# A change to a kernel

A Trainium2 kernel in Tile for eight cores. Each change is traced through the code before it is run; then its result is given, and at the end why.

## The inputs

From the reference program:

~~~python
kernel_name = 'mk_perceiver_d1_seqx_r4_82156e'
~~~

The reference program's inputs, by name, type and shape, before any split over the cores:

~~~text
x: bfloat16 [64, 32, 256]
ctx_1024: bfloat16 [64, 257, 256]
L0_xattn_Wk: bfloat16 [256, 256]
L0_xattn_Wv: bfloat16 [256, 256]
L0_xattn_bv: bfloat16 [256]
L0_xattn_Wq: bfloat16 [256, 256]
L0_xattn_bq: bfloat16 [256]
L0_xattn_Wo: bfloat16 [256, 256]
L0_xattn_bo: bfloat16 [256]
L0_attn_w_qkv: bfloat16 [256, 3072]
L0_attn_w_gate: bfloat16 [256, 1024]
L0_attn_w_out: bfloat16 [1024, 256]
L0_ffn_gate_w: bfloat16 [8, 256]
L0_ffn_w1: bfloat16 [8, 1024, 256]
L0_ffn_w2: bfloat16 [8, 256, 1024]
L0_ffn_w3: bfloat16 [8, 1024, 256]
~~~

## The kernel

This version passes the check below.

~~~python
import numpy as np
import ml_dtypes
from concourse import bass, mybir
from concourse.libnrt import PhysicalAddress
from concourse.replica_groups import get_dma_mask_from_physical, logical_to_physical_core_id
BF = mybir.dt.bfloat16
F32 = mybir.dt.float32
U32 = mybir.dt.uint32
I32 = mybir.dt.int32
ACT = mybir.ActivationFunctionType
OP = mybir.AluOpType
AX = mybir.AxisListType
GROUPS = [list(range(8))]
ALL = ("core_a", "core_b", "hbm")
EPS = 1e-5
CAP = 128
def input_shard_spec():
    return {
        "x": (ALL, None, None),
        "ctx_1024": (ALL, None, None),
    }
def _constants():
    p = np.arange(128)
    eye = (p[:, None] == p[None, :])
    batch_of = (p[:, None] // 32 == np.arange(4)[None, :])
    causal = (p[:, None] // 32 == p[None, :] // 32) & (p[:, None] <= p[None, :])
    before = p[:, None] < p[None, :]
    slots = np.broadcast_to(np.arange(1, 2 * CAP + 1)[None, :], (128, 2 * CAP))
    experts = np.broadcast_to(np.arange(8)[None, :], (128, 8))
    early = np.concatenate([eye, batch_of], axis=1)
    late = np.concatenate([causal, before, np.ones((128, 128)), slots, experts], axis=1)
    return early.astype(ml_dtypes.bfloat16), late.astype(ml_dtypes.bfloat16)
def kernel(tc, ins, outs):
    nc = tc.nc
    pe, dve, act, pool = nc.tensor, nc.vector, nc.scalar, nc.gpsimd
    out = outs[0]
    early_np, late_np = _constants()
    early_d = nc.inline_tensor(early_np, name="early_consts")
    late_d = nc.inline_tensor(late_np, name="late_consts")
    with tc.sbuf_pool(name="sb", bufs=1) as sb, \
            tc.sbuf_pool(name="wk", bufs=2) as wk, \
            tc.psum_pool(name="ps", bufs=7) as ps, \
            tc.psum_pool(name="pf", bufs=1) as pf, \
            tc.manual_schedule(engines={mybir.EngineType.PE, mybir.EngineType.Activation, mybir.EngineType.DVE}):
        def bank(name):
            return ps.tile([128, 512], F32, name=name, tag="mm")
        def tbank(name):
            return bank(name)[:].bitcast(BF)
        early = sb.tile([128, 132], BF, name="early")
        late = sb.tile([128, 3 * 128 + 2 * CAP + 8], BF, name="late")
        xin = sb.tile([128, 2, 256], BF, name="xin")
        wq = sb.tile([128, 2, 256], BF, name="wq")
        wk_ = sb.tile([128, 2, 256], BF, name="wkx")
        wv = sb.tile([128, 2, 256], BF, name="wv")
        wo = sb.tile([128, 2, 256], BF, name="wo")
        rows = sb.tile([1, 3, 256], BF, name="rows")
        ctx = [sb.tile([128, 4, 2, 256], BF, name=f"ctx{t}") for t in range(2)]
        cl = [sb.tile([4, 256], BF, name=f"cl{t}") for t in range(2)]
        gw = sb.tile([8, 256], BF, name="gw")
        wqkv = [sb.tile([128, 2, 1024], BF, name=f"wqkv{c}") for c in range(3)]
        wgate = sb.tile([128, 2, 1024], BF, name="wgate")
        wout = sb.tile([128, 8, 256], BF, name="wout")
        w1 = sb.tile([128, 8, 256], BF, name="w1")
        w3 = sb.tile([128, 8, 256], BF, name="w3")
        w2 = sb.tile([128, 2, 1024], BF, name="w2")
        def two(ap):
            return ap.rearrange("(a p) d -> p a d", p=128)
        ld = nc.sync.dma_start
        def load_ctx(b, q):
            q(out=ctx[b // 4][:, b % 4], in_=ins["ctx_1024"][b, 0:256, :].rearrange("(k p) d -> p k d", p=128))
        warm = sb.tile([128, 512], BF, name="warm")
        dve.memset(warm[:], 0.0)
        sc = act.dma_start
        ld(out=xin[:], in_=two(ins["x"][:].rearrange("b t d -> (b t) d")))
        sc(out=early[:], in_=early_d[:])
        load_ctx(0, ld)
        load_ctx(1, sc)
        ld(out=wq[:], in_=two(ins["L0_xattn_Wq"][:]))
        sc(out=wk_[:], in_=two(ins["L0_xattn_Wk"][:]))
        load_ctx(2, ld)
        load_ctx(3, sc)
        start_exp = sb.tile([128, 1], BF, name="start_exp")
        act.activation(start_exp[:], warm[:, 0:1], ACT.Exp)
        for j, nm in enumerate(("bq", "bv", "bo")):
            ld(out=rows[:, j, :], in_=ins["L0_xattn_" + nm][:].unsqueeze(0))
        for t in range(2):
            pool.dma_start(out=cl[t][:], in_=ins["ctx_1024"][4 * t:4 * t + 4, 256, :])
        ld(out=wo[:], in_=two(ins["L0_xattn_Wo"][:]))
        ld(out=wv[:], in_=two(ins["L0_xattn_Wv"][:]))
        ld(out=gw[:], in_=ins["L0_ffn_gate_w"][:])
        for b in range(4, 8):
            load_ctx(b, ld)
        for c in range(2):
            ld(out=wqkv[c][:], in_=two(ins["L0_attn_w_qkv"][:, 1024 * c:1024 * c + 1024]))
        ld(out=wqkv[2][:], in_=two(ins["L0_attn_w_qkv"][:, 2048:3072]))
        ld(out=wgate[:], in_=two(ins["L0_attn_w_gate"][:]))
        ld(out=late[:], in_=late_d[:])
        ld(out=wout[:], in_=two(ins["L0_attn_w_out"][:]))
        def load_expert(e, dsts):
            for dst, nm in zip(dsts, ("L0_ffn_w1", "L0_ffn_w3", "L0_ffn_w2")):
                ld(out=dst, in_=ins[nm][bass.ds(e, 1)].rearrange("o (a p) d -> p (o a) d", p=128))
        load_expert(nc.sync.partition_id(), (w1[:], w3[:], w2[:]))
        ident = early[:, 0:128]
        batch_of = early[:, 128:132]
        causal = late[:, 0:128]
        before = late[:, 128:256]
        ones = late[:, 256:384]
        slots = late[:, 384:384 + 2 * CAP]
        experts = late[:, 384 + 2 * CAP:]
        causal4 = causal.unsqueeze(1).to_broadcast([128, 4, 128])
        one_row = sb.tile([1, 128], BF, name="one_row")
        dve.memset(one_row[:], 1.0)
        neg_half = sb.tile([128, 1], F32, name="neg_half")
        dve.memset(neg_half[:], -0.5)
        vv = sb.tile([128, 2, 16, 65], BF, name="vv")
        dve.memset(vv[:, :, :, 64:65], 1.0)
        everys = [sb.tile([128, 8, 2, 128], BF, name=f"every{dh}") for dh in range(2)]
        identf = sb.tile([128, 128], F32, name="identf")
        filler = pf.tile([128, 512], F32, name="filler")
        def keep_warm(n):
            for i in range(n):
                pe.matmul(filler[:, 0:256], warm[:, 0:128], warm[:, 0:256], start=True, stop=True)
        def stats(src, tag):
            mv = sb.tile([128, 2], F32, name=f"mv_{tag}")
            rs = sb.tile([128, 1], F32, name=f"rs_{tag}")
            st = sb.tile([128, 6], F32, name=f"st_{tag}")
            dve.bn_stats(st[:], src)
            dve.bn_aggr(mv[:], st[:])
            dve.tensor_scalar(rs[:], mv[:, 1:2], EPS, None, op0=OP.add)
            pool.tensor_tensor(rs[:], rs[:], neg_half[:], op=OP.pow)
            return mv, rs
        def normalize(dst, src, mv, rs):
            dve.tensor_scalar(dst, src, mv[:, 0:1], rs[:], op0=OP.subtract, op1=OP.mult)
        def transpose_tok(src, dst, tag, copy):
            tb = tbank(f"tb_{tag}")
            for h in range(2):
                pe.transpose(tb[:, h * 128:h * 128 + 128], src[:, h * 128:h * 128 + 128], ident)
            copy(dst, tb[:, 0:256].rearrange("p (h t) -> p h t", h=2))
        amat = sb.tile([128, 2, 256], BF, name="amat")
        mmat = sb.tile([128, 2, 256], BF, name="mmat")
        woT = sb.tile([128, 2, 256], BF, name="woT")
        qb = sb.tile([128, 2], F32, name="qb")
        crow = sb.tile([1, 256], BF, name="crow")
        cb = sb.tile([128, 256], BF, name="cb")
        cols = sb.tile([128, 4], BF, name="cols")
        xc = sb.tile([128, 2, 256], F32, name="xc")
        x1 = sb.tile([128, 2, 256], F32, name="x1")
        x2 = sb.tile([128, 2, 256], F32, name="x2")
        ctxT = [sb.tile([128, 2, 4, 257], BF, name=f"ctxT{t}") for t in range(2)]
        xnT = [sb.tile([128, 2, 128], BF, name=f"xnT{t}") for t in range(2)]
        qT = [sb.tile([128, 2, 128], BF, name=f"qT{t}") for t in range(2)]
        pr = [sb.tile([128, 257], BF, name=f"pr{t}") for t in range(2)]
        pl = [sb.tile([128, 4], BF, name=f"pl{t}") for t in range(2)]
        sm = [sb.tile([128, 1], F32, name=f"sm{t}") for t in range(2)]
        rc = [sb.tile([128, 1], F32, name=f"rc{t}") for t in range(2)]
        pT = [sb.tile([128, 2, 128], BF, name=f"pT{t}") for t in range(2)]
        plT = [sb.tile([4, 128], BF, name=f"plT{t}") for t in range(2)]
        oT = [sb.tile([128, 2, 128], BF, name=f"oT{t}") for t in range(2)]
        def fold_qk():
            amat_ps = bank("amat_ps")
            for dh in range(2):
                for eh in range(2):
                    pe.matmul(amat_ps[:, dh * 256:dh * 256 + 256], wq[:, eh, dh * 128:dh * 128 + 128], wk_[:, eh, :], start=(eh == 0), stop=(eh == 1))
            act.copy(amat[:], amat_ps[:].rearrange("p (a d) -> p a d", a=2))
        def bias_cols(j):
            col_ps = bank(f"col_ps{j}")
            for eh in range(2):
                pe.matmul(col_ps[:, eh:eh + 1], rows[0:1, j, eh * 128:eh * 128 + 128], one_row[0:1, 0:1], start=True, stop=True)
            act.copy(cols[:, 2 * j:2 * j + 2], col_ps[:, 0:2])
        def fold_bq():
            qb_ps = bank("qb_ps")
            for dh in range(2):
                for eh in range(2):
                    pe.matmul(qb_ps[:, dh:dh + 1], wk_[:, eh, dh * 128:dh * 128 + 128], cols[:, eh:eh + 1], start=(eh == 0), stop=(eh == 1))
            act.copy(qb[:], qb_ps[:, 0:2])
        def transpose_wo():
            tb = tbank("woT")
            for eh in range(2):
                for fh in range(2):
                    pe.transpose(tb[:, eh * 256 + fh * 128:eh * 256 + fh * 128 + 128], wo[:, fh, eh * 128:eh * 128 + 128], ident)
            dve.tensor_copy(woT[:], tb[:, 0:512].rearrange("p (a d) -> p a d", a=2))
        def fold_vo():
            mmat_ps = bank("mmat_ps")
            for dh in range(2):
                for eh in range(2):
                    pe.matmul(mmat_ps[:, dh * 256:dh * 256 + 256], wv[:, eh, dh * 128:dh * 128 + 128], woT[:, eh, :], start=(eh == 0), stop=(eh == 1))
            act.copy(mmat[:], mmat_ps[:].rearrange("p (a d) -> p a d", a=2))
        def fold_bias():
            crow_ps = bank("crow_ps")
            for eh in range(2):
                pe.matmul(crow_ps[0:1, 0:256], cols[:, 2 + eh:3 + eh], woT[:, eh, :], start=(eh == 0), stop=False)
            pe.matmul(crow_ps[0:1, 0:256], one_row[0:1, 0:1], rows[0:1, 2, :], start=False, stop=True)
            act.copy(crow[:], crow_ps[0:1, 0:256])
        def bias_rows():
            cb_ps = bank("cb_ps")
            pe.matmul(cb_ps[:, 0:256], one_row[0:1, :], crow[:], start=True, stop=True)
            act.copy(cb[:], cb_ps[:, 0:256])
            for t in range(2):
                pool.tensor_tensor(xc[:, t], xin[:, t], cb[:], op=OP.add)
        def queries(t):
            q_ps = bank(f"q_ps{t}")
            for oh in range(2):
                for dh in range(2):
                    pe.matmul(q_ps[:, oh * 128:oh * 128 + 128], amat[:, dh, oh * 128:oh * 128 + 128], xnT[t][:, dh, :], start=(dh == 0), stop=(dh == 1))
            for oh in range(2):
                dve.tensor_scalar(qT[t][:, oh, :], q_ps[:, oh * 128:oh * 128 + 128], qb[:, oh:oh + 1], 1.0 / 16.0, op0=OP.add, op1=OP.mult)
        def last_keys():
            tb = tbank("clT")
            for t in range(2):
                for dh in range(2):
                    pe.transpose(tb[:, (t * 2 + dh) * 4:(t * 2 + dh) * 4 + 4], cl[t][:, dh * 128:dh * 128 + 128], ident[0:4, 0:4])
            for t in range(2):
                act.copy(ctxT[t][:, :, :, 256], tb[:, t * 8:t * 8 + 8].rearrange("p (h b) -> p h b", h=2))
        def context(t, b, eng):
            tb = tbank(f"ctxT{t}{b}")
            tv = tb[:, 0:512].rearrange("p (h k) -> p h k", h=2)
            for kt in range(2):
                for dh in range(2):
                    pe.transpose(tv[:, dh, kt * 128:kt * 128 + 128], ctx[t][:, b, kt, dh * 128:dh * 128 + 128], ident)
            eng(ctxT[t][:, :, b, 0:256], tv)
        def softmax(t):
            sp = bank(f"s_ps{t}")
            for b in range(4):
                for dh in range(2):
                    pe.matmul(sp[32 * b:32 * b + 32, 0:257], qT[t][:, dh, 32 * b:32 * b + 32], ctxT[t][:, dh, b, :], start=(dh == 0), stop=(dh == 1), tile_position=(0, 32 * b))
            nm = wk.tile([128, 1], F32, name=f"nm{t}", tag=f"nm{t}")
            dve.tensor_reduce(nm[:], sp[:, 0:257], axis=AX.X, op=OP.max, negate=True)
            act.activation(pr[t][:], sp[:, 0:257], ACT.Exp, bias=nm[:], scale=1.0, accum_out=sm[t][:])
        def last_probs(t):
            dve.tensor_tensor(pl[t][:], batch_of, pr[t][:, 256:257].to_broadcast([128, 4]), op=OP.mult)
            dve.reciprocal(rc[t][:], sm[t][:])
        def probs(t):
            tb = tbank(f"pT{t}")
            for kt in range(2):
                pe.transpose(tb[:, kt * 128:kt * 128 + 128], pr[t][:, kt * 128:kt * 128 + 128], ident)
            pe.transpose(tb[0:4, 256:384], pl[t][:], ident)
            dve.tensor_copy(pT[t][:], tb[:, 0:256].rearrange("p (k t) -> p k t", k=2))
            act.copy(plT[t][:], tb[0:4, 256:384])
        def gather(t):
            o_ps = bank(f"o_ps{t}")
            for dh in range(2):
                pe.matmul(o_ps[:, dh * 128:dh * 128 + 128], cl[t][:, dh * 128:dh * 128 + 128], plT[t][:], start=True, stop=False, skip_group_check=True)
                for b in range(4):
                    for kt in range(2):
                        pe.matmul(o_ps[:, dh * 128 + 32 * b:dh * 128 + 32 * b + 32], ctx[t][:, b, kt, dh * 128:dh * 128 + 128], pT[t][:, kt, 32 * b:32 * b + 32], start=False, stop=(kt == 1), skip_group_check=True)
            act.copy(oT[t][:], o_ps[:, 0:256].rearrange("p (h t) -> p h t", h=2))
        def project(t):
            a_ps = bank(f"a_ps{t}")
            for dh in range(2):
                pe.matmul(a_ps[:, 0:256], oT[t][:, dh, :], mmat[:, dh, :], start=(dh == 0), stop=(dh == 1))
            dve.scalar_tensor_tensor(x1[:, t], a_ps[:, 0:256], rc[t][:], xc[:, t], op0=OP.mult, op1=OP.add)
        gg = sb.tile([128, 2, 16, 64], BF, name="gg")
        xbT = [sb.tile([128, 2, 128], BF, name=f"xbT{t}") for t in range(2)]
        qk = [sb.tile([128, 8, 2, 128], BF, name=f"qk{t}") for t in range(2)]
        og = [sb.tile([128, 16, 64], BF, name=f"og{t}") for t in range(2)]
        ogT = [sb.tile([128, 8, 128], BF, name=f"ogT{t}") for t in range(2)]
        ams = {}
        exs = {}
        atss = {}
        def features(t, j2):
            f_ps = bank(f"f_ps{t}{j2}")
            for ji in range(2):
                j = 2 * j2 + ji
                for s in range(2):
                    for dh in range(2):
                        pe.matmul(f_ps[:, (2 * ji + s) * 128:(2 * ji + s) * 128 + 128], wqkv[s][:, dh, j * 128:j * 128 + 128], xbT[t][:, dh, :], start=(dh == 0), stop=(dh == 1))
            ex = wk.tile([128, 512], BF, name=f"ex{t}{j2}", tag="ex", bufs=4)
            act.activation(ex[:], f_ps[:], ACT.Exp)
            exs[t, j2] = ex, f_ps
        def clamp(t, j2, eng):
            ex, f_ps = exs[t, j2]
            eng.tensor_scalar(ex[:], ex[:], 1.0, None, op0=OP.min)
        def elu(t, j2):
            ex, f_ps = exs[t, j2]
            dve.scalar_tensor_tensor(qk[t][:, 2 * j2:2 * j2 + 2].rearrange("p j s t -> p (j s t)"), f_ps[:], 1.0, ex[:], op0=OP.add, op1=OP.max)
        def values(t, c):
            v_ps = bank(f"v_ps{t}{c}")
            for dh in range(2):
                pe.matmul(v_ps[:], xbT[t][:, dh, :], wqkv[2][:, dh, 512 * c:512 * c + 512], start=(dh == 0), stop=(dh == 1))
            act.copy(vv[:, t, 8 * c:8 * c + 8, 0:64], v_ps[:].rearrange("p (h d) -> p h d", h=8))
        def gates(t, c):
            g_ps = bank(f"g_ps{t}{c}")
            for dh in range(2):
                pe.matmul(g_ps[:], xbT[t][:, dh, :], wgate[:, dh, 512 * c:512 * c + 512], start=(dh == 0), stop=(dh == 1))
            act.activation(gg[:, t, 8 * c:8 * c + 8, :], g_ps[:].rearrange("p (h d) -> p h d", h=8), ACT.Tanh, scale=0.5)
        def scores(t, g):
            ats = [bank(f"at_ps{t}{g}{q}") for q in range(2)]
            for q in range(2):
                for i in range(4):
                    j = 4 * g + i
                    pe.matmul(ats[q][:, i * 128:i * 128 + 128], qk[t][64 * q:64 * q + 64, j, 1, :], qk[t][64 * q:64 * q + 64, j, 0, :], start=True, stop=True)
            atss[t, g] = ats
        def mask_scores(t, g):
            for q in range(2):
                am = wk.tile([128, 4, 128], BF, name=f"am{t}{g}{q}", tag=f"am{q}", bufs=2)
                dve.tensor_tensor(am[:], atss[t, g][q][:].rearrange("p (h t) -> p h t", h=4), causal4, op=OP.mult)
                ams[t, g, q] = am
        def mix(t, g):
            ogv = og[t][:].rearrange("p (g i q) d -> p g q i d", g=2, q=2)
            ggv = gg[:, t].rearrange("p (g i q) d -> p g q i d", g=2, q=2)
            nvs = []
            for q in range(2):
                n_ps = bank(f"n_ps{t}{g}{q}")
                nv = n_ps[:, 0:260].rearrange("p (h d) -> p h d", h=4)
                for i in range(4):
                    pe.matmul(nv[:, i, :], ams[t, g, q][:, i, :], vv[:, t, 8 * g + 2 * i + q, :], start=True, stop=True)
                nvs.append(nv)
            for q in range(2):
                nv = nvs[q]
                dn = wk.tile([128, 4], F32, name=f"dn{t}{g}{q}", tag="dn")
                dve.tensor_scalar(dn[:], nv[:, :, 64], 2.0, 2e-6, op0=OP.mult, op1=OP.add)
                og1 = wk.tile([128, 4, 64], BF, name=f"og1{t}{g}{q}", tag="og1")
                dve.scalar_tensor_tensor(og1[:], ggv[:, g, q], 1.0, nv[:, :, 0:64], op0=OP.add, op1=OP.mult)
                rd = wk.tile([128, 4], F32, name=f"rd{t}{g}{q}", tag="rd")
                dve.reciprocal(rd[:], dn[:])
                eng = dve if (t, g, q) == (1, 1, 1) else pool
                eng.tensor_tensor(ogv[:, g, q], og1[:], rd[:].unsqueeze(2).to_broadcast([128, 4, 64]), op=OP.mult)
        def flip(t, half):
            ogf = og[t][:].rearrange("p h d -> p (h d)")
            tb = tbank(f"ogT{t}{half}")
            for kt in range(4):
                pe.transpose(tb[:, kt * 128:kt * 128 + 128], ogf[:, (4 * half + kt) * 128:(4 * half + kt) * 128 + 128], ident)
            act.copy(ogT[t][:, 4 * half:4 * half + 4], tb[:, 0:512].rearrange("p (k t) -> p k t", k=4))
        y_ps = {}
        def output(t, half):
            if half == 0:
                y_ps[t] = bank(f"y_ps{t}")
            for kt in range(4 * half, 4 * half + 4):
                pe.matmul(y_ps[t][:, 0:256], ogT[t][:, kt, :], wout[:, kt, :], start=(kt == 0), stop=(kt == 7))
        def residual(t):
            dve.tensor_tensor(x2[:, t], x1[:, t], y_ps[t][:, 0:256], op=OP.add)
        gcT = sb.tile([128, 2, 8], F32, name="gcT")
        gcen = sb.tile([8, 256], F32, name="gcen")
        def centre_router():
            gsum = sb.tile([8, 1], F32, name="gsum")
            dve.tensor_reduce(gsum[:], gw[:], axis=AX.X, op=OP.add)
            dve.tensor_scalar(gsum[:], gsum[:], 1.0 / 256.0, None, op0=OP.mult)
            dve.tensor_scalar(gcen[:], gw[:], gsum[:], None, op0=OP.subtract)
        woutT = sb.tile([128, 2, 8, 128], BF, name="woutT")
        gch = sb.tile([128, 2, 16], BF, name="gch")
        wog = sb.tile([128, 2, 8, 8], BF, name="wog")
        wogf = sb.tile([128, 8, 8], F32, name="wogf")
        x1T = [sb.tile([128, 2, 128], F32, name=f"x1T{t}") for t in range(2)]
        def router_weights():
            g_ps = bank("gcT_ps")
            for dh in range(2):
                pe.transpose(g_ps[:, dh * 8:dh * 8 + 8], gcen[:, dh * 128:dh * 128 + 128], identf[0:8, 0:8])
            act.copy(gcT[:], g_ps[:, 0:16].rearrange("p (h e) -> p h e", h=2))
            dve.tensor_copy(gch[:, :, 0:8], gcT[:])
            dve.tensor_tensor(gch[:, :, 8:16], gcT[:], gch[:, :, 0:8], op=OP.subtract)
        def flip_wout(dh, eng):
            tb = tbank("woutT")
            for kt in range(8):
                pe.transpose(tb[:, kt * 128:kt * 128 + 128], wout[:, kt, dh * 128:dh * 128 + 128], ident)
            eng(woutT[:, dh], tb[:].rearrange("p (a b) -> p a b", a=8))
        def fold_router():
            r_ps = bank("wog_ps")
            rv = r_ps[:, 0:128].rearrange("p (k e) -> p k e", k=8)
            for kt in range(8):
                for dh in range(2):
                    pe.matmul(rv[:, kt, :], woutT[:, dh, kt, :], gch[:, dh, :], start=(dh == 0), stop=(dh == 1))
            act.copy(wogf[:], rv[:, :, 8:16])
            dve.tensor_tensor(wogf[:], wogf[:], rv[:, :, 0:8], op=OP.add)
            dve.tensor_copy(wog[:, 0], wogf[:])
            dve.tensor_tensor(wog[:, 1], wogf[:], wog[:, 0], op=OP.subtract)
        def flip_x1(t):
            xt_ps = bank(f"xt_ps{t}")
            for h in range(2):
                pe.transpose(xt_ps[:, h * 128:h * 128 + 128], x1[:, t, h * 128:h * 128 + 128], identf[:])
            act.copy(x1T[t][:], xt_ps[:, 0:256].rearrange("p (k t) -> p k t", k=2))
        m8 = sb.tile([128, 2, 8], F32, name="m8")
        i8 = sb.tile([128, 2, 8], U32, name="i8")
        oh = sb.tile([128, 2, 2, 8], F32, name="oh")
        mask = sb.tile([128, 2, 8], BF, name="mask")
        posm = sb.tile([128, 2, 8], F32, name="posm")
        xh = sb.tile([128, 2, 256], BF, name="xh")
        pick = sb.tile([128, 2, 8, CAP], BF, name="pick")
        cstats = {}
        sc_ps = {}
        def router_scores(t, half):
            if half == 0:
                sc_ps[t] = bank(f"sc_ps{t}")
                for h in range(2):
                    pe.matmul(sc_ps[t][:, 0:8], x1T[t][:, h, :], gcT[:, h, :], start=(h == 0), stop=False)
            for kt in range(4 * half, 4 * half + 4):
                for part in range(2):
                    pe.matmul(sc_ps[t][:, 0:8], ogT[t][:, kt, :], wog[:, part, kt, :], start=False, stop=(kt == 7 and part == 1))
        def router_top(t):
            dve.max(m8[:, t], sc_ps[t][:, 0:8])
            dve.max_index(i8[:, t], m8[:, t], sc_ps[t][:, 0:8])
            dve.tensor_tensor(oh[:, t], experts.unsqueeze(1).to_broadcast([128, 2, 8]), i8[:, t, 0:2].unsqueeze(2).to_broadcast([128, 2, 8]), op=OP.is_equal)
            dve.tensor_tensor(mask[:, t], oh[:, t, 0], oh[:, t, 1], op=OP.add)
        def router_slots(t):
            pos_ps = bank(f"pos_ps{t}")
            if t == 1:
                pe.matmul(pos_ps[:, 0:8], ones, mask[:, 0], start=True, stop=False)
            pe.matmul(pos_ps[:, 0:8], before, mask[:, t], start=(t == 0), stop=True)
            dve.scalar_tensor_tensor(posm[:, t], pos_ps[:, 0:8], 1.0, mask[:, t], op0=OP.add, op1=OP.mult)
        def router_rows(t):
            normalize(xh[:, t], x2[:, t], *cstats[t])
        def picks(t, h):
            dve.tensor_tensor(pick[:, t, :, 64 * h:64 * h + 64], slots[:, 64 * h:64 * h + 64].unsqueeze(1).to_broadcast([128, 8, 64]), posm[:, t].unsqueeze(2).to_broadcast([128, 8, 64]), op=OP.is_equal)
        w1T = sb.tile([128, 2, 8, 128], BF, name="w1T")
        w3T = sb.tile([128, 2, 8, 128], BF, name="w3T")
        w2T = sb.tile([128, 8, 256], BF, name="w2T")
        def flip_up(src, dst, dh):
            tb = tbank("wT")
            for ht in range(8):
                pe.transpose(tb[:, ht * 128:ht * 128 + 128], src[:, ht, dh * 128:dh * 128 + 128], ident)
            act.copy(dst[:, dh], tb[:].rearrange("p (a b) -> p a b", a=8))
        def flip_down(src, dst, dh):
            tb = tbank("w2T")
            for ht in range(8):
                pe.transpose(tb[:, ht * 128:ht * 128 + 128], src[:, dh, ht * 128:ht * 128 + 128], ident)
            act.copy(dst[:, :, dh * 128:dh * 128 + 128], tb[:].rearrange("p (a b) -> p a b", a=8))
        def up_weights(k, dh):
            flip_up(*((w1, w1T), (w3, w3T))[k], dh)
        def down_weights(dh):
            flip_down(w2, w2T, dh)
        keep_warm(17)
        ln = {}
        for t in range(2):
            ln[t] = stats(xin[:, t], f"a{t}")
        xn = [sb.tile([128, 256], BF, name=f"xn{t}") for t in range(2)]
        def ln_in(t):
            transpose_tok(xn[t], xnT[t][:], f"xn{t}", dve.tensor_copy)
        for t in range(2):
            normalize(xn[t][:], xin[:, t], *ln[t])
        xb = [sb.tile([128, 256], BF, name=f"xb{t}") for t in range(2)]
        def ln_mid(t):
            transpose_tok(xb[t], xbT[t][:], f"xb{t}", dve.tensor_copy)
        dc, ac = dve.tensor_copy, act.copy
        ln_in(0)
        context(0, 0, ac)
        context(0, 1, dc)
        fold_qk()
        ln_in(1)
        bias_cols(0)
        context(0, 2, dc)
        context(0, 3, ac)
        bias_cols(1)
        fold_bq()
        last_keys()
        queries(0)
        transpose_wo()
        queries(1)
        softmax(0)
        fold_bias()
        context(1, 0, dc)
        context(1, 1, ac)
        last_probs(0)
        bias_rows()
        context(1, 2, dc)
        probs(0)
        context(1, 3, dc)
        fold_vo()
        softmax(1)
        gather(0)
        dve.tensor_copy(identf[:], ident)
        last_probs(1)
        probs(1)
        project(0)
        ln[0] = stats(x1[:, 0], "b0")
        gather(1)
        keep_warm(8)
        centre_router()
        normalize(xb[0][:], x1[:, 0], *ln[0])
        router_weights()
        ln_mid(0)
        project(1)
        ln[1] = stats(x1[:, 1], "b1")
        features(0, 0)
        clamp(0, 0, dve)
        elu(0, 0)
        features(0, 1)
        values(0, 0)
        normalize(xb[1][:], x1[:, 1], *ln[1])
        clamp(0, 1, dve)
        elu(0, 1)
        ln_mid(1)
        features(0, 2)
        clamp(0, 2, pool)
        scores(0, 0)
        mask_scores(0, 0)
        features(0, 3)
        clamp(0, 3, dve)
        gates(0, 0)
        elu(0, 3)
        features(1, 0)
        elu(0, 2)
        clamp(1, 0, dve)
        mix(0, 0)
        elu(1, 0)
        features(1, 1)
        clamp(1, 1, pool)
        scores(0, 1)
        mask_scores(0, 1)
        flip_x1(0)
        values(0, 1)
        values(1, 0)
        gates(0, 1)
        features(1, 2)
        clamp(1, 2, dve)
        elu(1, 1)
        flip_wout(0, ac)
        mix(0, 1)
        scores(1, 0)
        elu(1, 2)
        mask_scores(1, 0)
        features(1, 3)
        clamp(1, 3, pool)
        flip(0, 0)
        gates(1, 0)
        flip_wout(1, ac)
        mix(1, 0)
        elu(1, 3)
        values(1, 1)
        flip(0, 1)
        scores(1, 1)
        fold_router()
        mask_scores(1, 1)
        gates(1, 1)
        output(0, 0)
        up_weights(0, 0)
        mix(1, 1)
        flip_x1(1)
        flip(1, 0)
        output(0, 1)
        router_scores(0, 0)
        router_scores(0, 1)
        router_top(0)
        residual(0)
        output(1, 0)
        flip(1, 1)
        router_scores(1, 0)
        router_slots(0)
        cstats[0] = stats(x2[:, 0], "c0")
        up_weights(0, 1)
        picks(0, 0)
        router_scores(1, 1)
        output(1, 1)
        router_top(1)
        residual(1)
        up_weights(1, 0)
        router_slots(1)
        cstats[1] = stats(x2[:, 1], "c1")
        router_rows(0)
        picks(1, 0)
        router_rows(1)
        up_weights(1, 1)
        recvs = []
        wt = sb.tile([128, 2, 4], F32, name="wt")
        comb = sb.tile([128, 2, 8], F32, name="comb")
        silu_ready = sb.tile([128, 1], F32, name="silu_ready")
        def dispatch(h):
            send = sb.tile([128, 8, 2, 64], BF, name=f"send{h}")
            recv = sb.tile([128, 8, 2, 64], BF, name=f"recv{h}")
            for dh in range(2):
                d_ps = bank(f"d_ps{h}{dh}")
                for t in range(2):
                    pe.matmul(d_ps[:], xh[:, t, dh * 128:dh * 128 + 128], pick[:, t, :, 64 * h:64 * h + 64], start=(t == 0), stop=(t == 1))
                eng = act.copy if dh == 0 else dve.tensor_copy
                eng(send[:, :, dh, :], d_ps[:].rearrange("p (e c) -> p e c", e=8))
            sendf = send[:].rearrange("p e h c -> p e (h c)")
            recvf = recv[:].rearrange("p e h c -> p e (h c)")
            with tc.collective(replica_groups=GROUPS, shared_outs=[recvf], sems=1, stream=f"disp{h}") as cc:
                inc = cc.remote_dma_broadcast_einops(recvf, sendf, remote_sem=cc.sems[0], rearrange="R p S f -> S p R f")
                cc.wait_inc(cc.sems[0], inc, acquire=[recvf])
            recvs.append(recv)
        dispatch(0)
        full_ps = bank("full_ps")
        for t in range(2):
            pe.matmul(full_ps[:, 0:8], ones, mask[:, t], start=(t == 0), stop=(t == 1))
        down_weights(0)
        dve.tensor_tensor(wt[:, :, 0], m8[:, :, 1], m8[:, :, 0], op=OP.subtract)
        for t in range(2):
            dve.tensor_tensor(wt[:, t, 0:1], wt[:, t, 0:1], cstats[t][1][:], op=OP.mult)
        act.activation(wt[:, :, 1], wt[:, :, 0], ACT.Exp)
        act.activation(silu_ready[:], wt[:, 0, 1:2], ACT.Silu)
        down_weights(1)
        fullest = sb.tile([128, 1], F32, name="fullest")
        dve.tensor_reduce(fullest[:], full_ps[:, 0:8], axis=AX.X, op=OP.max)
        fullest_i = sb.tile([128, 1], I32, name="fullest_i")
        dve.tensor_copy(fullest_i[:], fullest[:])
        picks(0, 1)
        picks(1, 1)
        dve.tensor_scalar(wt[:, :, 0], wt[:, :, 1], 1.0, None, op0=OP.add)
        dve.reciprocal(wt[:, :, 2], wt[:, :, 0])
        dve.tensor_tensor(wt[:, :, 3], wt[:, :, 2], wt[:, :, 1], op=OP.mult)
        dve.tensor_tensor(oh[:], oh[:], wt[:, :, 2:4].unsqueeze(3).to_broadcast([128, 2, 2, 8]), op=OP.mult)
        dve.tensor_tensor(comb[:], oh[:, :, 0], oh[:, :, 1], op=OP.add)
        used = nc.values_load(fullest_i[0:1, 0:1], engines=mybir.ALL_ENGINES, min_val=0, max_val=256)
        late_comb = sb.tile([128, 2, 8], F32, name="late_comb")
        xhT = sb.tile([128, 2, 2, 128], BF, name="xhT")
        late_sl = sb.tile([128, 256], BF, name="late_sl")
        raw1, raw3 = [w[:].rearrange("p a (b d) -> p (a b) d", b=4) for w in wqkv[0:2]]
        raw2 = wqkv[2][:]
        flat1 = wgate[:].rearrange("p a (b d) -> p a b d", b=8)
        flat3, flat2 = [c[:].rearrange("p b k d -> p (b k d)") for c in ctx]
        flat3 = flat3.rearrange("p (a b d) -> p a b d", a=2, b=8)
        flat2 = flat2.rearrange("p (a d) -> p a d", a=8)
        lateT = qk[0][:].rearrange("p j s t -> p j (s t)")
        with tc.If(used > CAP):
            dve.scalar_tensor_tensor(late_comb[:], posm[:], float(CAP) + 0.5, comb[:], op0=OP.is_gt, op1=OP.mult)
            for t in range(2):
                transpose_tok(xh[:, t], xhT[:, :, t, :], f"late{t}", dve.tensor_copy)
            with tc.For_i(0, 8) as e:
                load_expert(e, (raw1, raw3, raw2))
                for dh in range(2):
                    flip_up(raw1, flat1, dh)
                    flip_up(raw3, flat3, dh)
                    flip_down(raw2, flat2, dh)
                for ht in range(8):
                    h1 = bank(f"late_h1{ht}")
                    h3 = bank(f"late_h3{ht}")
                    for wT, hp in ((flat1, h1), (flat3, h3)):
                        for dh in range(2):
                            pe.matmul(hp[:, 0:256], wT[:, dh, ht, :], xhT[:, dh].rearrange("p t c -> p (t c)"), start=(dh == 0), stop=(dh == 1))
                    act.activation(late_sl[:], h1[:, 0:256], ACT.Silu)
                    dve.tensor_tensor(lateT[:, ht], late_sl[:], h3[:, 0:256], op=OP.mult)
                for t in range(2):
                    yp = bank(f"late_y{t}")
                    for ht in range(8):
                        pe.matmul(yp[:, 0:256], lateT[:, ht, t * 128:t * 128 + 128], flat2[:, ht, :], start=(ht == 0), stop=(ht == 7))
                    dve.scalar_tensor_tensor(x2[:, t], yp[:, 0:256], late_comb[:, t, bass.ds(e, 1)], x2[:, t], op0=OP.mult, op1=OP.add)
        pwT = sb.tile([CAP, 8, 2, 128], BF, name="pwT")
        pw = sb.tile([128, 2, 8, CAP], BF, name="pw")
        def weigh(t, g):
            dve.tensor_tensor(pw[:, t, 4 * g:4 * g + 4], pick[:, t, 4 * g:4 * g + 4], comb[:, t, 4 * g:4 * g + 4].unsqueeze(2).to_broadcast([128, 4, CAP]), op=OP.mult)
        def scatter_weights(t):
            tb = tbank(f"pwT{t}")
            for e in range(8):
                pe.transpose(tb[:, e * 128:e * 128 + 128], pw[:, t, e], ident)
            act.copy(pwT[:, :, t, :], tb[:].rearrange("p (e t) -> p e t", e=8))
        hT = sb.tile([128, 8, 8, CAP], BF, name="hT")
        for half in range(2):
            for ht in range(8):
                h1 = bank(f"h1{half}{ht}")
                h3 = bank(f"h3{half}{ht}")
                for wT, hp in ((w1T, h1), (w3T, h3)):
                    for dh in range(2):
                        pe.matmul(hp[:], wT[:, dh, ht, :], recvs[half][:, :, dh, :], start=(dh == 0), stop=(dh == 1))
                sl = wk.tile([128, 512], BF, name=f"sl{half}{ht}", tag="sl", bufs=3)
                act.activation(sl[:], h1[:], ACT.Silu)
                dve.tensor_tensor(hT[:, ht, :, 64 * half:64 * half + 64], sl[:].rearrange("p (r c) -> p r c", r=8), h3[:].rearrange("p (r c) -> p r c", r=8), op=OP.mult)
                if half == 0 and ht == 0:
                    dispatch(1)
                if half == 0 and ht in (2, 3, 4, 5):
                    weigh((ht - 2) // 2, ht % 2)
        scatter_weights(0)
        scatter_weights(1)
        yrecvs = []
        res = [sb.tile([128, 2, 128], BF, name=f"res{dh}") for dh in range(2)]
        def return_rows(dh, groups, between=None):
            ysend = sb.tile([CAP, 8, 128], BF, name=f"ysend{dh}")
            yrecv = sb.tile([CAP, 8, 128], BF, name=f"yrecv{dh}")
            yrecvs.append(yrecv)
            for i, (r0, r1) in enumerate(groups):
                yp = bank(f"yp{dh}{r0}")
                for r in range(r0, r1):
                    for ht in range(8):
                        pe.matmul(yp[:, (r - r0) * 128:(r - r0) * 128 + 128], hT[:, ht, r, :], w2T[:, ht, dh * 128:dh * 128 + 128], start=(ht == 0), stop=(ht == 7))
                eng = dve.tensor_copy if i == len(groups) - 1 else act.copy
                eng(ysend[:, r0:r1], yp[:, 0:(r1 - r0) * 128].rearrange("p (r d) -> p r d", d=128))
                if between and i == 0:
                    between()
            with tc.collective(replica_groups=GROUPS, shared_outs=[yrecv[:]], sems=1, stream=f"back{dh}") as cc:
                inc = cc.remote_dma_broadcast_einops(yrecv[:], ysend[:], remote_sem=cc.sems[0], rearrange="R p S f -> S p R f")
                cc.wait_inc(cc.sems[0], inc, acquire=[yrecv[:]])
        sums = {}
        def gather_rows(dh):
            for t in range(2):
                r_ps = bank(f"r_ps{t}{dh}")
                for e in range(8):
                    pe.matmul(r_ps[:, 0:128], pwT[:, e, t, :], yrecvs[dh][:, e, :], start=(e == 0), stop=(e == 7))
                sums[t, dh] = r_ps
        def add_rows(dh):
            for t in range(2):
                dve.tensor_tensor(res[dh][:, t, :], x2[:, t, dh * 128:dh * 128 + 128], sums[t, dh][:, 0:128], op=OP.add)
        ov = out[:].rearrange("b q d -> (b q) d").rearrange("(r t p) d -> p r t d", r=8, t=2)
        def publish(dh):
            with tc.collective(replica_groups=GROUPS, shared_outs=[everys[dh][:]], sems=1, stream=f"rows{dh}") as cc:
                for arm in tc.SwitchCoreId([mybir.EngineType.Pool, mybir.EngineType.SP], n=512):
                    rank = arm.logical % 8
                    root = arm.logical - rank
                    arrivals = 0
                    for r in range(1, 8):
                        src = logical_to_physical_core_id(root + r, arm.node_id_4)
                        dst = logical_to_physical_core_id(root, arm.node_id_4)
                        engines = get_dma_mask_from_physical(src, dst)
                        arrivals += bin(engines).count("1")
                        if r == rank:
                            pa = PhysicalAddress.from_phys(dst)
                            cc.remote_dma(everys[dh][:, rank], res[dh][:], remote_sem=cc.sems[0], pid=pa.pnc, routing_id=pa.rid, dma_engine_mask=engines)
                    if rank == 0:
                        nc.sync.dma_start(out=ov[:, 0, :, dh * 128:dh * 128 + 128], in_=res[dh][:])
                        cc.wait_entry_barrier(synchronizes=[everys[dh][:]])
                        cc.wait_inc(cc.sems[0], arrivals, acquire=[everys[dh][:]])
                        for t in range(2):
                            nc.sync.dma_start(out=ov[:, 1:8, t, dh * 128:dh * 128 + 128], in_=everys[dh][:, 1:8, t, :])
        return_rows(0, ((0, 4), (4, 8)))
        return_rows(1, ((0, 4), (4, 6), (6, 8)), lambda: gather_rows(0))
        add_rows(0)
        publish(0)
        keep_warm(8)
        gather_rows(1)
        add_rows(1)
        publish(1)
~~~

## The check

Each version is built for the chip and then run in the instruction-level simulator with its race detector on. The run must end, and the outputs must be finite and agree with the reference within bounds. A version can fail by a data race, a semaphore race, a deadlock, NaN or inf, wrong values, a read of memory that it has not written, or a refusal by the build. The simulator fills memory that was never written with NaN and refuses most reads of bytes that still belong to an earlier tile. Tile gives a tile its slot at its first write; tiles of one tag take their slots in the order in which the code first writes them, while other ready work may be reordered; a deadlock over slots is found when the kernel is built. The race detector takes semaphore waits and drains, with what follows from them, as order. Queue order serves between TensorE's matmuls and transposes, except in the row-tile case below; on another engine it does not order a compute instruction's write after an earlier compute instruction's read, whatever the distance. It also counts as data races, when nothing orders them, two engines on one PSUM bank and 32-partition quadrant, reads included; two matmuls from different row tiles of one tiling mode into one bank and quadrant; and two Pool instructions in which different Q7 cores both read or both write the same 16 partitions, the cores being counted from each operand's start partition. A wait on an engine's compute instruction covers its earlier compute instructions. Most reads of SBUF or PSUM bytes last written under another tensor's name are refused, padding included.

## Change 1, to the kernel above

~~~diff
--- before.py
+++ after.py
@@ -131,8 +131,8 @@
             return mv, rs
         def normalize(dst, src, mv, rs):
             dve.tensor_scalar(dst, src, mv[:, 0:1], rs[:], op0=OP.subtract, op1=OP.mult)
-        def transpose_tok(src, dst, tag, copy):
-            tb = tbank(f"tb_{tag}")
+        def transpose_tok(src, dst, tag, copy, tb=None):
+            tb = tbank(f"tb_{tag}") if tb is None else tb
             for h in range(2):
                 pe.transpose(tb[:, h * 128:h * 128 + 128], src[:, h * 128:h * 128 + 128], ident)
             copy(dst, tb[:, 0:256].rearrange("p (h t) -> p h t", h=2))
@@ -390,11 +390,16 @@
             dve.max_index(i8[:, t], m8[:, t], sc_ps[t][:, 0:8])
             dve.tensor_tensor(oh[:, t], experts.unsqueeze(1).to_broadcast([128, 2, 8]), i8[:, t, 0:2].unsqueeze(2).to_broadcast([128, 2, 8]), op=OP.is_equal)
             dve.tensor_tensor(mask[:, t], oh[:, t, 0], oh[:, t, 1], op=OP.add)
+        full_ps = []
         def router_slots(t):
             pos_ps = bank(f"pos_ps{t}")
             if t == 1:
                 pe.matmul(pos_ps[:, 0:8], ones, mask[:, 0], start=True, stop=False)
             pe.matmul(pos_ps[:, 0:8], before, mask[:, t], start=(t == 0), stop=True)
+            if t == 1:
+                full_ps.append(bank("full_ps"))
+                for u in range(2):
+                    pe.matmul(full_ps[0][:, 0:8], ones, mask[:, u], start=(u == 0), stop=(u == 1))
             dve.scalar_tensor_tensor(posm[:, t], pos_ps[:, 0:8], 1.0, mask[:, t], op0=OP.add, op1=OP.mult)
         def router_rows(t):
             normalize(xh[:, t], x2[:, t], *cstats[t])
@@ -403,16 +408,16 @@
         w1T = sb.tile([128, 2, 8, 128], BF, name="w1T")
         w3T = sb.tile([128, 2, 8, 128], BF, name="w3T")
         w2T = sb.tile([128, 8, 256], BF, name="w2T")
-        def flip_up(src, dst, dh):
-            tb = tbank("wT")
+        def flip_up(src, dst, dh, tb=None):
+            tb = tbank("wT") if tb is None else tb
             for ht in range(8):
                 pe.transpose(tb[:, ht * 128:ht * 128 + 128], src[:, ht, dh * 128:dh * 128 + 128], ident)
-            act.copy(dst[:, dh], tb[:].rearrange("p (a b) -> p a b", a=8))
-        def flip_down(src, dst, dh):
-            tb = tbank("w2T")
+            act.copy(dst[:, dh], tb.rearrange("p (a b) -> p a b", a=8))
+        def flip_down(src, dst, dh, tb=None):
+            tb = tbank("w2T") if tb is None else tb
             for ht in range(8):
                 pe.transpose(tb[:, ht * 128:ht * 128 + 128], src[:, dh, ht * 128:ht * 128 + 128], ident)
-            act.copy(dst[:, :, dh * 128:dh * 128 + 128], tb[:].rearrange("p (a b) -> p a b", a=8))
+            act.copy(dst[:, :, dh * 128:dh * 128 + 128], tb.rearrange("p (a b) -> p a b", a=8))
         def up_weights(k, dh):
             flip_up(*((w1, w1T), (w3, w3T))[k], dh)
         def down_weights(dh):
@@ -462,72 +467,73 @@
         project(0)
         ln[0] = stats(x1[:, 0], "b0")
         gather(1)
-        keep_warm(8)
-        centre_router()
+        keep_warm(5)
         normalize(xb[0][:], x1[:, 0], *ln[0])
-        router_weights()
         ln_mid(0)
         project(1)
         ln[1] = stats(x1[:, 1], "b1")
         features(0, 0)
         clamp(0, 0, dve)
+        features(0, 1)
         elu(0, 0)
-        features(0, 1)
-        values(0, 0)
         normalize(xb[1][:], x1[:, 1], *ln[1])
         clamp(0, 1, dve)
+        values(0, 0)
+        ln_mid(1)
         elu(0, 1)
-        ln_mid(1)
+        features(1, 0)
+        scores(0, 0)
+        mask_scores(0, 0)
+        features(1, 1)
+        clamp(1, 0, dve)
+        elu(1, 0)
+        gates(0, 0)
+        clamp(1, 1, dve)
+        elu(1, 1)
         features(0, 2)
         clamp(0, 2, pool)
-        scores(0, 0)
-        mask_scores(0, 0)
+        mix(0, 0)
+        values(1, 0)
+        scores(1, 0)
+        centre_router()
+        mask_scores(1, 0)
         features(0, 3)
-        clamp(0, 3, dve)
-        gates(0, 0)
+        clamp(0, 3, pool)
+        gates(1, 0)
+        elu(0, 2)
+        flip_x1(0)
+        features(1, 2)
+        clamp(1, 2, pool)
+        router_weights()
+        mix(1, 0)
         elu(0, 3)
-        features(1, 0)
-        elu(0, 2)
-        clamp(1, 0, dve)
-        mix(0, 0)
-        elu(1, 0)
-        features(1, 1)
-        clamp(1, 1, pool)
+        flip_wout(0, ac)
+        values(0, 1)
         scores(0, 1)
+        flip(0, 0)
         mask_scores(0, 1)
-        flip_x1(0)
-        values(0, 1)
-        values(1, 0)
-        gates(0, 1)
-        features(1, 2)
-        clamp(1, 2, dve)
-        elu(1, 1)
-        flip_wout(0, ac)
-        mix(0, 1)
-        scores(1, 0)
-        elu(1, 2)
-        mask_scores(1, 0)
         features(1, 3)
         clamp(1, 3, pool)
-        flip(0, 0)
-        gates(1, 0)
+        gates(0, 1)
         flip_wout(1, ac)
-        mix(1, 0)
+        elu(1, 2)
+        flip_x1(1)
+        mix(0, 1)
+        up_weights(0, 0)
+        values(1, 1)
         elu(1, 3)
-        values(1, 1)
+        fold_router()
+        scores(1, 1)
+        flip(1, 0)
+        gates(1, 1)
+        mask_scores(1, 1)
         flip(0, 1)
-        scores(1, 1)
-        fold_router()
-        mask_scores(1, 1)
-        gates(1, 1)
         output(0, 0)
-        up_weights(0, 0)
+        router_scores(0, 0)
+        output(0, 1)
+        router_scores(0, 1)
         mix(1, 1)
-        flip_x1(1)
-        flip(1, 0)
-        output(0, 1)
-        router_scores(0, 0)
-        router_scores(0, 1)
+        up_weights(0, 1)
         router_top(0)
         residual(0)
         output(1, 0)
@@ -535,60 +541,57 @@
         router_scores(1, 0)
         router_slots(0)
         cstats[0] = stats(x2[:, 0], "c0")
-        up_weights(0, 1)
         picks(0, 0)
         router_scores(1, 1)
         output(1, 1)
+        up_weights(1, 0)
         router_top(1)
         residual(1)
-        up_weights(1, 0)
         router_slots(1)
         cstats[1] = stats(x2[:, 1], "c1")
         router_rows(0)
+        up_weights(1, 1)
         picks(1, 0)
-        router_rows(1)
-        up_weights(1, 1)
         recvs = []
+        d_banks = {}
         wt = sb.tile([128, 2, 4], F32, name="wt")
+        ohw = sb.tile([128, 2, 2, 8], F32, name="ohw")
         comb = sb.tile([128, 2, 8], F32, name="comb")
         silu_ready = sb.tile([128, 1], F32, name="silu_ready")
+        fullest = sb.tile([128, 1], F32, name="fullest")
+        fullest_i = sb.tile([128, 1], I32, name="fullest_i")
+        def pack(h):
+            for dh in range(2):
+                d_banks[h, dh] = bank(f"d_ps{h}{dh}")
+                for t in range(2):
+                    pe.matmul(d_banks[h, dh][:], xh[:, t, dh * 128:dh * 128 + 128], pick[:, t, :, 64 * h:64 * h + 64], start=(t == 0), stop=(t == 1))
         def dispatch(h):
             send = sb.tile([128, 8, 2, 64], BF, name=f"send{h}")
             recv = sb.tile([128, 8, 2, 64], BF, name=f"recv{h}")
             for dh in range(2):
-                d_ps = bank(f"d_ps{h}{dh}")
-                for t in range(2):
-                    pe.matmul(d_ps[:], xh[:, t, dh * 128:dh * 128 + 128], pick[:, t, :, 64 * h:64 * h + 64], start=(t == 0), stop=(t == 1))
                 eng = act.copy if dh == 0 else dve.tensor_copy
-                eng(send[:, :, dh, :], d_ps[:].rearrange("p (e c) -> p e c", e=8))
+                eng(send[:, :, dh, :], d_banks[h, dh][:].rearrange("p (e c) -> p e c", e=8))
             sendf = send[:].rearrange("p e h c -> p e (h c)")
             recvf = recv[:].rearrange("p e h c -> p e (h c)")
             with tc.collective(replica_groups=GROUPS, shared_outs=[recvf], sems=1, stream=f"disp{h}") as cc:
                 inc = cc.remote_dma_broadcast_einops(recvf, sendf, remote_sem=cc.sems[0], rearrange="R p S f -> S p R f")
                 cc.wait_inc(cc.sems[0], inc, acquire=[recvf])
             recvs.append(recv)
-        dispatch(0)
-        full_ps = bank("full_ps")
-        for t in range(2):
-            pe.matmul(full_ps[:, 0:8], ones, mask[:, t], start=(t == 0), stop=(t == 1))
-        down_weights(0)
-        dve.tensor_tensor(wt[:, :, 0], m8[:, :, 1], m8[:, :, 0], op=OP.subtract)
-        for t in range(2):
-            dve.tensor_tensor(wt[:, t, 0:1], wt[:, t, 0:1], cstats[t][1][:], op=OP.mult)
-        act.activation(wt[:, :, 1], wt[:, :, 0], ACT.Exp)
-        act.activation(silu_ready[:], wt[:, 0, 1:2], ACT.Silu)
-        down_weights(1)
-        fullest = sb.tile([128, 1], F32, name="fullest")
-        dve.tensor_reduce(fullest[:], full_ps[:, 0:8], axis=AX.X, op=OP.max)
-        fullest_i = sb.tile([128, 1], I32, name="fullest_i")
+        def gate_weights():
+            dve.tensor_tensor(wt[:, :, 0], m8[:, :, 1], m8[:, :, 0], op=OP.subtract)
+            for t in range(2):
+                dve.tensor_tensor(wt[:, t, 0:1], wt[:, t, 0:1], cstats[t][1][:], op=OP.mult)
+            act.activation(wt[:, :, 1], wt[:, :, 0], ACT.Exp)
+        def combine_weights():
+            dve.tensor_scalar(wt[:, :, 0], wt[:, :, 1], 1.0, None, op0=OP.add)
+            dve.reciprocal(wt[:, :, 2], wt[:, :, 0])
+            dve.tensor_tensor(wt[:, :, 3], wt[:, :, 2], wt[:, :, 1], op=OP.mult)
+            dve.tensor_tensor(ohw[:], oh[:], wt[:, :, 2:4].unsqueeze(3).to_broadcast([128, 2, 2, 8]), op=OP.mult)
+            dve.tensor_tensor(comb[:], ohw[:, :, 0], ohw[:, :, 1], op=OP.add)
+        dve.tensor_reduce(fullest[:], full_ps[0][:, 0:8], axis=AX.X, op=OP.max)
         dve.tensor_copy(fullest_i[:], fullest[:])
-        picks(0, 1)
-        picks(1, 1)
-        dve.tensor_scalar(wt[:, :, 0], wt[:, :, 1], 1.0, None, op0=OP.add)
-        dve.reciprocal(wt[:, :, 2], wt[:, :, 0])
-        dve.tensor_tensor(wt[:, :, 3], wt[:, :, 2], wt[:, :, 1], op=OP.mult)
-        dve.tensor_tensor(oh[:], oh[:], wt[:, :, 2:4].unsqueeze(3).to_broadcast([128, 2, 2, 8]), op=OP.mult)
-        dve.tensor_tensor(comb[:], oh[:, :, 0], oh[:, :, 1], op=OP.add)
+        router_rows(1)
+        pack(0)
         used = nc.values_load(fullest_i[0:1, 0:1], engines=mybir.ALL_ENGINES, min_val=0, max_val=256)
         late_comb = sb.tile([128, 2, 8], F32, name="late_comb")
         xhT = sb.tile([128, 2, 2, 128], BF, name="xhT")
@@ -600,29 +603,39 @@
         flat3 = flat3.rearrange("p (a b d) -> p a b d", a=2, b=8)
         flat2 = flat2.rearrange("p (a d) -> p a d", a=8)
         lateT = qk[0][:].rearrange("p j s t -> p j (s t)")
+        late_tb = filler[:].bitcast(BF)
         with tc.If(used > CAP):
+            gate_weights()
+            combine_weights()
             dve.scalar_tensor_tensor(late_comb[:], posm[:], float(CAP) + 0.5, comb[:], op0=OP.is_gt, op1=OP.mult)
             for t in range(2):
-                transpose_tok(xh[:, t], xhT[:, :, t, :], f"late{t}", dve.tensor_copy)
+                transpose_tok(xh[:, t], xhT[:, :, t, :], f"late{t}", dve.tensor_copy, late_tb)
             with tc.For_i(0, 8) as e:
                 load_expert(e, (raw1, raw3, raw2))
                 for dh in range(2):
-                    flip_up(raw1, flat1, dh)
-                    flip_up(raw3, flat3, dh)
-                    flip_down(raw2, flat2, dh)
+                    flip_up(raw1, flat1, dh, late_tb)
+                    flip_up(raw3, flat3, dh, late_tb)
+                    flip_down(raw2, flat2, dh, late_tb)
                 for ht in range(8):
-                    h1 = bank(f"late_h1{ht}")
-                    h3 = bank(f"late_h3{ht}")
+                    h1 = filler[:, 0:256]
+                    h3 = filler[:, 256:512]
                     for wT, hp in ((flat1, h1), (flat3, h3)):
                         for dh in range(2):
-                            pe.matmul(hp[:, 0:256], wT[:, dh, ht, :], xhT[:, dh].rearrange("p t c -> p (t c)"), start=(dh == 0), stop=(dh == 1))
-                    act.activation(late_sl[:], h1[:, 0:256], ACT.Silu)
-                    dve.tensor_tensor(lateT[:, ht], late_sl[:], h3[:, 0:256], op=OP.mult)
+                            pe.matmul(hp, wT[:, dh, ht, :], xhT[:, dh].rearrange("p t c -> p (t c)"), start=(dh == 0), stop=(dh == 1))
+                    act.activation(late_sl[:], h1, ACT.Silu)
+                    dve.tensor_tensor(lateT[:, ht], late_sl[:], h3, op=OP.mult)
                 for t in range(2):
-                    yp = bank(f"late_y{t}")
+                    yp = filler
                     for ht in range(8):
                         pe.matmul(yp[:, 0:256], lateT[:, ht, t * 128:t * 128 + 128], flat2[:, ht, :], start=(ht == 0), stop=(ht == 7))
                     dve.scalar_tensor_tensor(x2[:, t], yp[:, 0:256], late_comb[:, t, bass.ds(e, 1)], x2[:, t], op0=OP.mult, op1=OP.add)
+        dispatch(0)
+        gate_weights()
+        act.activation(silu_ready[:], wt[:, 0, 1:2], ACT.Silu)
+        down_weights(0)
+        picks(0, 1)
+        picks(1, 1)
+        combine_weights()
         pwT = sb.tile([CAP, 8, 2, 128], BF, name="pwT")
         pw = sb.tile([128, 2, 8, CAP], BF, name="pw")
         def weigh(t, g):
@@ -644,7 +657,10 @@
                 act.activation(sl[:], h1[:], ACT.Silu)
                 dve.tensor_tensor(hT[:, ht, :, 64 * half:64 * half + 64], sl[:].rearrange("p (r c) -> p r c", r=8), h3[:].rearrange("p (r c) -> p r c", r=8), op=OP.mult)
                 if half == 0 and ht == 0:
+                    pack(1)
                     dispatch(1)
+                if half == 0 and ht == 1:
+                    down_weights(1)
                 if half == 0 and ht in (2, 3, 4, 5):
                     weigh((ht - 2) // 2, ht % 2)
         scatter_weights(0)
@@ -699,9 +715,11 @@
                         for t in range(2):
                             nc.sync.dma_start(out=ov[:, 1:8, t, dh * 128:dh * 128 + 128], in_=everys[dh][:, 1:8, t, :])
         return_rows(0, ((0, 4), (4, 8)))
-        return_rows(1, ((0, 4), (4, 6), (6, 8)), lambda: gather_rows(0))
-        add_rows(0)
-        publish(0)
+        def first_half():
+            gather_rows(0)
+            add_rows(0)
+            publish(0)
+        return_rows(1, ((0, 4), (4, 6), (6, 8)), first_half)
         keep_warm(8)
         gather_rows(1)
         add_rows(1)
~~~

### Trace

1. Hunks in the diff's order.
   - `transpose_tok`, `flip_up`, `flip_down` take an optional PSUM view `tb`.
   - `router_slots(1)` now fills `full_ps` (tag "mm").
   - The attention/router calls are reordered. `keep_warm(8)` becomes 5.
   - `dispatch` is split into `pack` (two banks kept in `d_banks`) and `dispatch`. `gate_weights`, `combine_weights` and tile `ohw` (128 bytes) are new.
   - The `tc.If` body computes its own weights and uses only `filler` in PSUM. `dispatch(0)`, weights, `down_weights(0)` and `picks(·,1)` follow the If.
   - `pack(1)` at ht 0, `down_weights(1)` at ht 1.
   - `add_rows(0)` and `publish(0)` move inside `return_rows(1)`.

2. Are the operands of the reordered attention calls written first?
   - `scores(0,0)` reads j 0..3 of `qk[0]`, from `elu(0,0)` and `elu(0,1)`; both are above it.
   - `scores(1,0)` follows `elu(1,0)` and `elu(1,1)`. `scores(0,1)` follows `elu(0,2)` and `elu(0,3)`. `scores(1,1)` follows `elu(1,2)` and `elu(1,3)`.
   - `features(1,0)` follows `ln_mid(1)`, which follows `normalize(xb[1]...)`.
   - `mix(0,0)` needs `values(0,0)` and `gates(0,0)`; `mix(1,0)` needs `values(1,0)` and `gates(1,0)`; `mix(0,1)` needs `values(0,1)` and `gates(0,1)`; `mix(1,1)` needs `values(1,1)` and `gates(1,1)`. All stand above their reader.
   - Every read follows its writer.

3. The router chain: `centre_router` writes `gcen` before `router_weights`, which writes `gcT` and `gch` before `fold_router`; both `flip_wout` calls also precede it. `flip(0,0)`, `flip(0,1)` and `flip(1,0)` follow `mix(0,0)`, `mix(0,1)` and `mix(1,0)`, and `flip(1,1)` follows `mix(1,1)`. `flip_x1(0)` and `flip_x1(1)` precede the two `router_scores(t,0)`. `output(0,0)` and `router_scores(0,0)` hold open groups at once, but `y_ps[0]` and `sc_ps[0]` are two tiles of [128,512] fp32, each one bank, so no `first_mm` clears the other's bits. Closed.

4. Can seven slots of "mm" run out? PE, ACT and DVE keep the written order, so a slot cycle needs more than seven banks live between first write and last read.
   - First trips: f00, f01, and after `elu(0,0)` f01 plus one.
   - `scores(0,0)`: f10 plus 2 makes 3.
   - Middle: at `mix(1,0)` f03 and f12 are live, plus two n_ps: 4. At `flip(0,0)`: f12, two at_ps and one make 4.
   - `mix(1,1)`: y0, sc0 and two n_ps make 4.
   - Last: at `up_weights(1,0)` y1, sc1 and the flip bank make 3. `full_ps` stays through `up_weights(1,1)`: 2. `pack(0)`: 2 held over the If, which takes none.
   - In `return_rows(1)`, group 0's bank is read by the ACT copy before `between()`, so two r_ps banks stand alone.
   - The peak is 4 of 7; no cycle.

5. SBUF tags: "ex" has 4 slots; at most two exponents are open, e.g. (0,2) and (0,3), then (0,3) and (1,2). "am0" and "am1" have 2 slots and each `mask_scores` is consumed by its `mix` before the next mask. "og1", "dn" and "rd" are used as before. Closed.

6. Space: `ohw` is 2·2·8·4 = 128 bytes. The large tiles and work slots come to roughly 195 KiB at most against about 208 KiB usable. Growth is negligible.

7. The new `full_ps` group: `ones` by `mask[:, 0]` with start, then `mask[:, 1]` with stop. Both masks exist, `mask[:, 1]` from `router_top(1)`. The name `full_ps` is bound to the list before `router_slots` is called, and `tensor_reduce` reads `full_ps[0][:, 0:8]` before `values_load`. The value is the same count as before.

8. `pack(0)` reads `xh` and `pick[..., 0:64]`. `router_rows(0)`, `router_rows(1)`, `picks(0,0)` and `picks(1,0)` all precede it. `dispatch(0)` reads `d_banks[0, dh]` after the If. Could the If overwrite them? Its PSUM writes all name `filler`, from pool `pf`, which has its own bank. `pack(1)` follows `picks(0,1)` and `picks(1,1)`, and the If reads but never writes `xh` or `pick`. Closed.

9. The late path in `filler`. `late_tb = filler[:].bitcast(BF)` is 1024 bf16 columns, the same view `tbank` gives. Eight transposes of 128 fill all 1024, and `tb.rearrange` acts on an access pattern, as `tbank` already returned one. `transpose_tok` writes and reads 0:256 only.
   For ht = 0: h1 in columns 0:256 runs start (dh 0), stop (dh 1); then h3 in 256:512. Does h3's start spoil h1? The Trainium skill, on PSUM, states that `first_mm` clears bits of the bank and not data; h1's group is already finished, so its data stays.
   Could ACT read h1 while PE writes h3, one bank? Both are ranges of one tile, and Tile serializes same-bank pairs of two engines within a tensor. DVE reads h3 only with `late_sl` ready, so it follows ACT. At ht = 1 the first matmul waits for both readers, and so to ht = 7; `yp` then reuses columns 0:256. `keep_warm(8)` after it writes the same tile under the same tracking.

10. The doubled weights. If the branch is taken, `gate_weights` and `combine_weights` run twice. Does the second run read a changed input? `m8`, `cstats` and `oh` are only read; the product goes to `ohw`, whereas the former `oh[:]` in place would have been scaled twice. `wt` columns 0 to 3 are all rewritten before reading in the second run.
    If the branch is skipped, `wt`, `ohw` and `comb` get their first executed write after it: `gate_weights` writes columns 0 and 1 before `silu_ready` reads column 1, and `combine_weights` writes `comb` before `weigh` at ht 2. No unwritten read on either path. `late_comb` is read only inside the If. First writes inside the block give slots in a `bufs=1` pool with a tile each, so no other name shares them.

11. The If may now delay one core's `dispatch(0)`. Peers wait longer, but the branch contains no collective, so no wait is circular. `x2` changed inside the If is read later only by `add_rows`; `router_rows` ran earlier, as before.

12. `down_weights(1)` at ht 1 writes `w2T` before `return_rows(0)` reads it. `weigh` covers four blocks at ht 2..5, before `scatter_weights`.

13. `publish(0)` now precedes the back1 send. On rank 0, Pool or SP may sit in `cc.wait_inc(cc.sems[0], arrivals, ...)` before back1. Do the other seven need rank 0's back1 to send rows0? Their `res[0]` needs `gather_rows(0)`, which needs only back0, sent by every core in `return_rows(0)`. No cycle. `yrecvs[0]` is the first appended, so `gather_rows(0)` still indexes the right tile. `stream=f"rows{dh}"` and `stream=f"back{dh}"` keep distinct semaphores as far as printed; the collective's internals are left out.

14. Pool work: the clamps moved to Pool work on SBUF `ex` in place, partitions starting at 0 in each operand, so a Q7 core meets only its own 16 partitions. None touches PSUM, which GpSimd cannot access.

15. Weighing: no fault was found. The riskiest access is the late path's sharing of one bank by h1 and h3, closed by the single tile `filler` and the order of the two groups; next is `publish(0)` ahead of back1, closed because rows0 depends on back0 alone. The remaining doubt is how tiles first written inside the If, and PSUM tiles held across it, are handled. The forecast is a pass.

Verdict before the run: it passes the check (chance of passing: 78 in 100).

### Result

The version passed the check.

## Why change 1 passed

A near version deadlocked:

~~~text
concourse.bass_interp.DeadlockException: Deadlock detected!
Tile tb_late0_1052 (needed by I-1041, BassTileConditionalBlock from kernel.py::606) is waiting for a slot of tag 'mm' of pool 'ps' (bufs=7); only 2 of that tag's slots are held (by d_ps00_1018, d_ps01_1021), but this control-flow block can't start until as many are free as its body uses.
If the tiles on a line above must be live at the same time, raise bufs= for their tag or give some of them another tag.
Core 0, ins I-1221, InstTensorCopy from kernel.py::573 deadlocked waiting for instruction I-1041, BassTileConditionalBlock from kernel.py::606 to start in instruction I-1221
[cut]
~~~

From that version to this one:

~~~diff
--- before.py
+++ after.py
@@ -132,6 +132,6 @@
         def normalize(dst, src, mv, rs):
             dve.tensor_scalar(dst, src, mv[:, 0:1], rs[:], op0=OP.subtract, op1=OP.mult)
-        def transpose_tok(src, dst, tag, copy):
-            tb = tbank(f"tb_{tag}")
+        def transpose_tok(src, dst, tag, copy, tb=None):
+            tb = tbank(f"tb_{tag}") if tb is None else tb
             for h in range(2):
                 pe.transpose(tb[:, h * 128:h * 128 + 128], src[:, h * 128:h * 128 + 128], ident)
@@ -409,14 +409,14 @@
         w3T = sb.tile([128, 2, 8, 128], BF, name="w3T")
         w2T = sb.tile([128, 8, 256], BF, name="w2T")
-        def flip_up(src, dst, dh):
-            tb = tbank("wT")
+        def flip_up(src, dst, dh, tb=None):
+            tb = tbank("wT") if tb is None else tb
             for ht in range(8):
                 pe.transpose(tb[:, ht * 128:ht * 128 + 128], src[:, ht, dh * 128:dh * 128 + 128], ident)
-            act.copy(dst[:, dh], tb[:].rearrange("p (a b) -> p a b", a=8))
-        def flip_down(src, dst, dh):
-            tb = tbank("w2T")
+            act.copy(dst[:, dh], tb.rearrange("p (a b) -> p a b", a=8))
+        def flip_down(src, dst, dh, tb=None):
+            tb = tbank("w2T") if tb is None else tb
             for ht in range(8):
                 pe.transpose(tb[:, ht * 128:ht * 128 + 128], src[:, dh, ht * 128:ht * 128 + 128], ident)
-            act.copy(dst[:, :, dh * 128:dh * 128 + 128], tb[:].rearrange("p (a b) -> p a b", a=8))
+            act.copy(dst[:, :, dh * 128:dh * 128 + 128], tb.rearrange("p (a b) -> p a b", a=8))
         def up_weights(k, dh):
             flip_up(*((w1, w1T), (w3, w3T))[k], dh)
@@ -604,4 +604,5 @@
         flat2 = flat2.rearrange("p (a d) -> p a d", a=8)
         lateT = qk[0][:].rearrange("p j s t -> p j (s t)")
+        late_tb = filler[:].bitcast(BF)
         with tc.If(used > CAP):
             gate_weights()
@@ -609,21 +610,21 @@
             dve.scalar_tensor_tensor(late_comb[:], posm[:], float(CAP) + 0.5, comb[:], op0=OP.is_gt, op1=OP.mult)
             for t in range(2):
-                transpose_tok(xh[:, t], xhT[:, :, t, :], f"late{t}", dve.tensor_copy)
+                transpose_tok(xh[:, t], xhT[:, :, t, :], f"late{t}", dve.tensor_copy, late_tb)
             with tc.For_i(0, 8) as e:
                 load_expert(e, (raw1, raw3, raw2))
                 for dh in range(2):
-                    flip_up(raw1, flat1, dh)
-                    flip_up(raw3, flat3, dh)
-                    flip_down(raw2, flat2, dh)
+                    flip_up(raw1, flat1, dh, late_tb)
+                    flip_up(raw3, flat3, dh, late_tb)
+                    flip_down(raw2, flat2, dh, late_tb)
                 for ht in range(8):
-                    h1 = bank(f"late_h1{ht}")
-                    h3 = bank(f"late_h3{ht}")
+                    h1 = filler[:, 0:256]
+                    h3 = filler[:, 256:512]
                     for wT, hp in ((flat1, h1), (flat3, h3)):
                         for dh in range(2):
-                            pe.matmul(hp[:, 0:256], wT[:, dh, ht, :], xhT[:, dh].rearrange("p t c -> p (t c)"), start=(dh == 0), stop=(dh == 1))
-                    act.activation(late_sl[:], h1[:, 0:256], ACT.Silu)
-                    dve.tensor_tensor(lateT[:, ht], late_sl[:], h3[:, 0:256], op=OP.mult)
+                            pe.matmul(hp, wT[:, dh, ht, :], xhT[:, dh].rearrange("p t c -> p (t c)"), start=(dh == 0), stop=(dh == 1))
+                    act.activation(late_sl[:], h1, ACT.Silu)
+                    dve.tensor_tensor(lateT[:, ht], late_sl[:], h3, op=OP.mult)
                 for t in range(2):
-                    yp = bank(f"late_y{t}")
+                    yp = filler
                     for ht in range(8):
                         pe.matmul(yp[:, 0:256], lateT[:, ht, t * 128:t * 128 + 128], flat2[:, ht, :], start=(ht == 0), stop=(ht == 7))
~~~

The riskiest place is the `tc.If(used > CAP)` block, which now starts between `pack(0)` and `dispatch(0)`. `pack(0)` leaves two "mm" banks, `d_banks[0, 0]` and `d_banks[0, 1]`, whose only readers are the copies in `dispatch(0)` after the block. In the near version the block's body took its PSUM from `bank(...)`.

The message states the deciding rule: the block "can't start until as many are free as its body uses". Only two slots were held, by `d_ps00_1018` and `d_ps01_1021`, so five of seven were free, and the body wanted more. The TensorCopy I-1221 comes from line 573, which by the diff's line numbers is the copy `eng(send[:, :, dh, :], ...)` out of `d_banks` in `dispatch`, and it stood behind block I-1041; the banks could not be released before it, and the block could not start before their release.

`late_tb = filler[:].bitcast(BF)`, `h1 = filler[:, 0:256]`, `h3 = filler[:, 256:512]` and `yp = filler` remove every "mm" tile from the body. `filler` is allocated in `pf` and was already written by `keep_warm`, so the block asks for no slot of `ps`. In the first kernel `dispatch(0)` and the `fullest` reduction stood above the block, so their banks could be released before it.

On a chip. No chip run of this version is shown, and a pass in the simulator leaves that open.

The trace in hindsight. The forecast was right. Step 8 decided it: it placed the two `d_banks` across the block and noted that the block's PSUM is all `filler`; step 4 adds "2 held over the If, which takes none". The trace counted live banks only and did not know that a block claims its whole body's slots before it starts; the result settles the doubt in step 15 about PSUM tiles held across the If.

Step 4's counts hold, its peak of 4 included, but its premise that "a slot cycle needs more than seven banks live" is false: the near version deadlocked with two banks held, because the block asked for more than the five that were free. Step 8 has a harmless slip: the If reads `xh` but does not read `pick`.

Step 13 rested on left-out collective internals; here `cc.wait_inc` itself holds no engine, so "may sit in" it is false.

To carry over. When PSUM tiles that a Tile control-flow block's body does not use are kept live across it, check that the slots left free cover all the tiles of their tag that the body uses and that hold no slot yet, or that the body draws on none.
